# A change to a kernel

A Trainium2 kernel in raw Bass. Each change is traced through the code before it is run; then its result is given, and at the end why.

## The inputs

From the reference program:

~~~python
kernel_name = 'mk_prb_d1_jaxref_r8_c9dc63'
_drawn_inputs = setup_inputs
def setup_inputs(seed: int=0):
    np.random.seed(seed)
    _w = jnp.asarray
    def _L0_attn_setup():
        import jax, jax.numpy as jnp
        import numpy as np
        HEADS = 16
        SCALE = 8.0
        EPS = 1e-12
        def _l2norm(t):
            n = jnp.sqrt(jnp.sum(t * t, axis=-1, keepdims=True))
            return t / jnp.maximum(n, EPS)
        key = jax.random.key(seed)
        k0, k1, k2, k3, k4 = jax.random.split(key, 5)
        b, n, d = (1, 512, 128)
        w_scale = 1.0 / np.sqrt(d)
        return {'x': jax.random.normal(k0, (b, n, d), dtype=jnp.float32), 'Wq': jax.random.normal(k1, (d, d), dtype=jnp.float32) * w_scale, 'Wk': jax.random.normal(k2, (d, d), dtype=jnp.float32) * w_scale, 'Wv': jax.random.normal(k3, (d, d), dtype=jnp.float32) * w_scale, 'Wo': jax.random.normal(k4, (d, d), dtype=jnp.float32) * w_scale}
    _L0_attn_in = _L0_attn_setup()
    def _L0_ffn_setup():
        import jax, jax.numpy as jnp
        import numpy as np
        B, S, H, M, E, K = (4, 256, 128, 512, 8, 2)
        key = jax.random.key(seed)
        ks = jax.random.split(key, 6)
        x = jax.random.normal(ks[0], (B, S, H), dtype=jnp.float32)
        Wr = jax.random.normal(ks[1], (E, H), dtype=jnp.float32) * (1.0 / np.sqrt(H))
        W1 = jax.random.normal(ks[2], (E, M, H), dtype=jnp.float32) * np.sqrt(2.0 / (H + M))
        b1 = jax.random.normal(ks[3], (E, M), dtype=jnp.float32) * 1e-06
        W2 = jax.random.normal(ks[4], (E, H, M), dtype=jnp.float32) * np.sqrt(2.0 / (H + M))
        b2 = jax.random.normal(ks[5], (E, H), dtype=jnp.float32) * 1e-06
        return {'x': x, 'Wr': Wr, 'W1': W1, 'b1': b1, 'W2': W2, 'b2': b2}
    _L0_ffn_in = _L0_ffn_setup()
    _d = {'L0_attn_x': _L0_attn_in['x'], 'L0_attn_Wq': _L0_attn_in['Wq'], 'L0_attn_Wk': _L0_attn_in['Wk'], 'L0_attn_Wv': _L0_attn_in['Wv'], 'L0_attn_Wo': _L0_attn_in['Wo'], 'L0_ffn_Wr': _L0_ffn_in['Wr'], 'L0_ffn_W1': _L0_ffn_in['W1'], 'L0_ffn_b1': _L0_ffn_in['b1'], 'L0_ffn_W2': _L0_ffn_in['W2'], 'L0_ffn_b2': _L0_ffn_in['b2']}
    _x0 = _d['L0_attn_x']
    _d['L0_attn_x'] = jax.random.normal(jax.random.fold_in(jax.random.key(seed), 1), (16, 512, 128), dtype=_x0.dtype)
    del _x0
    return _d
def setup_inputs(seed=0):
    import zlib
    import numpy as np
    out = dict(_drawn_inputs(seed))
    spreads = {}
    factors = {}
    for name, (base, spread) in spreads.items():
        noise = np.random.default_rng([zlib.crc32(name.encode()), seed]).standard_normal(out[name].shape)
        drawn = base * np.exp(spread * noise) if base else spread * noise
        out[name] = jnp.asarray(drawn.astype(out[name].dtype))
    for name, factor in factors.items():
        out[name] = (out[name] * factor).astype(out[name].dtype)
    return out
~~~

## The kernel

This version passes the check below. Parts that the changes do not touch are left out, as marked.

~~~python
from contextlib import ExitStack
import concourse.bass as bass
from concourse import mybir
P = 128
ALU = mybir.AluOpType
ACT = mybir.ActivationFunctionType
AX = mybir.AxisListType
F32 = mybir.dt.float32
F16 = mybir.dt.float16
I32 = mybir.dt.int32
def build(nc, x, Wq, Wk, Wv, Wo, Wr, W1, b1, W2_, b2, out):
    NB, N, D = x.shape
    E, M, _ = W1.shape
    H, DH = 16, D // 16
    TB = N // P
    T = NB * TB
    QH, NQ = 4, H // 4
    MC = M // P
    TOPK = 2
# ... lines 20 to 24 left out
    HALF = NB // 2
    EARLY = (TOPK * HALF * N - E * (FT - 1) + FT - 1) // FT
    COVER = (TOPK * HALF * N + E * (FT - 1)) // FT
    BACK0 = COVER + 7
    MOVES = TB * TOPK
    SCALE, NORM_EPS, LN_EPS = 8.0, 1e-12, 1e-5
    UP = 64.0
    NQK = 2 * H
    WV0, WEND = E + 2 * D, E + 3 * D
    B1C, W2C, B2C = M, M + MC, 2 * M + MC
    WX = B2C + D
# ... lines 36 to 41 left out
    VW = 2 * DH + 2
    with ExitStack() as ctx:
# ... lines 44 to 53 left out
        xn_rows = dram("xn_rows", [NB, N, D])
        xn_cols = dram("xn_cols", [NB, D, N])
        slot_x = dram("slot_x", [SLOTS + E * FT, D])
        slot_y = dram("slot_y", [SLOTS, D])
        identf = sb("identf", [P, P])
        identh = sb("identh", [P, P], F16)
        before = sb("before", [P, P], F16)
        ones = sb("ones", [P, P], F16)
        causal = sb("causal", [P, P])
        zeros = sb("zeros", [P, D])
# ... lines 64 to 67 left out
        wo = sb("wo", [P, D])
        wexp = sb("wexp", [P, E, WX])
        b1n = sb("b1n", [E * MC, P])
        acc = sb("acc", [P, T, D])
        xs = sb("xs", [P, 2, 2, TB, D])
# ... lines 73 to 76 left out
        xns = sb("xns", [P, 2, TB, D])
# ... lines 78 to 85 left out
        sq = flat_prob[:, 2 * M:2 * M + 2 * TB * 2 * D].rearrange("p (s t c) -> p s t c", s=2, t=TB)
# ... lines 87 to 113 left out
        qn = sb("qn", [P, NQK, DH])
        dup = sb("dup", [P, TB, 2, H, 4 * DH], F16)
        qks = sb("qks", [P, 2, 2, NQ, N], F16)
        v = sb("v", [P, 2, TB * H, VW])
# ... lines 118 to 124 left out
        rows = sb("rows", [P, 2, TOPK, TB, D])
# ... lines 126 to 137 left out
        assert 2 * MC * FT + 2 * WX <= UN * UW and D == P and NB * TB * E == 512
        psum = ctx.enter_context(nc.psum_tensor("psum", [P, 8, 512], F32))
        score = [psum[:, 2 * s:2 * s + 2, :].rearrange("p a b -> p (a b)") for s in range(2)]
        ps_o, ps_pa, ps_pc = psum[:, 4, :], psum[:, 5, :], psum[:, 7, :]
        ps_pick = psum[:, 6, 3 * D:3 * D + FFN_TILES]
# ... lines 143 to 154 left out
        pick_ready, picked, plan_ready = sems("pick_ready picked plan_ready")
        xt_in, proj_done, rn_done, qn_done, proj_evac = sems("xt_in proj_done rn_done qn_done proj_evac")
# ... lines 157 to 159 left out
        pv_done, o_evac, otr_done = sems("pv_done o_evac otr_done")
        rs_done, norm_done, ontr_done, ot_ready = sems("rs_done norm_done ontr_done ot_ready")
        outp_done, added, idx_ready, combined, stored = sems("outp_done added idx_ready combined stored")
# ... lines 163 to 166 left out
        def some(count):
            return not isinstance(count, int) or count > 0
        def counted_by(eng, count):
            return count if isinstance(count, int) else eng.to_reg(count)
        def known(i, value):
            return isinstance(i, int) and i == value
# ... lines 173 to 188 left out
        def attention(eng, body, between):
            for b in range(3):
                body(b, b % 2)
            with eng.Fori(1, HALF // 2 - 1) as i:
                body(2 * i + 1, 1)
                body(2 * i + 2, 0)
            body(HALF - 1, 1)
            between()
            body(HALF, 0, second=True)
            with eng.Fori(HALF // 2, NB // 2 - 2) as i:
                body(2 * i + 1, 1, second=True)
                body(2 * i + 2, 0, second=True)
            body(NB - 3, 1, second=True)
            body(NB - 2, 0, second=True)
            body(NB - 1, 1, second=True, last=True)
# ... lines 204 to 212 left out
        def _(sp):
# ... lines 214 to 240 left out
            sp.dma_start(wall[:, E:E + D], Wq).then_inc(w_in, 16)
            sp.dma_start(wall[:, E + D:WV0], Wk).then_inc(w_in, 16)
# ... lines 243 to 254 left out
            b2_all = b2.rearrange("e d -> (e d)").rearrange("(a e d) -> a e d", a=1, e=E).broadcast_to([P, E, D])
# ... lines 256 to 258 left out
            nothing = zeros[:].rearrange("p (a d) -> p a d", a=1).broadcast_to([P, SLOTS // P - TOPK * T, D])
# ... lines 260 to 264 left out
            def load_rows(m, j):
                if some(8 * MOVES * (m - j)):
                    sp.wait_ge(moved[j], 8 * MOVES * (m - j))
# ... lines 268 to 272 left out
            def turn_qk(b, t, par):
                tiles, units = counted_by(sp, TB * b + t + 1), counted_by(sp, UN * NQ * (b - 1))
# ... lines 275 to 285 left out
            for e in range(E):
                k = sp.value_load(last_i[0:1, e:e + 1], min_val=0, max_val=FFN_TILES + E - 1)
                nothing = zeros[:].rearrange("p (a d) -> p a d", a=1).broadcast_to([P, FJ, D])
# ... lines 289 to 293 left out
            def store_out(m):
                sp.wait_ge(added, m + 1)
                sp.dma_start(batch_rows(out, m), acc[:, at(TB * m, TB), :]).then_inc(stored, 16)
            def body(b, par, second=False, last=False):
                if not last:
                    for t in range(TB):
                        turn_qk(b + 1, t, 1 - par)
                if not (last or known(b, HALF - 1)):
                    if not known(b, NB - 2):
                        load_xt(b + 2)
                if not second:
                    if not known(b, 0):
                        load_rows(b + 1, 1 - par)
                else:
                    if not known(b, HALF):
                        count = counted_by(sp, MOVES * (b - 1))
                        sp.wait_ge(made, 1)
                        sp.wait_ge(combined, count)
                        store_out(b - HALF - 1)
# ... lines 313 to 320 left out
            def between():
                for j in range(2):
                    sp.wait_ge(moved[j], 8 * MOVES * HALF)
                for k in range(3):
                    load_tile(k, k % 2)
                load_rows(HALF + 1, 1)
                def step(k, s):
                    if isinstance(k, int) and k + 3 == EARLY:
                        for j in range(2):
                            sp.wait_ge(moved[j], 8 * MOVES * NB)
# ... lines 331 to 334 left out
                    if known(k, 3):
                        load_xt(HALF + 1)
                    if isinstance(k, int) and k < 4:
                        load_acc(T // 2 + T // 8 * k, T // 8)
                    if isinstance(k, int) and k % 3 == 1 and HALF + 1 + k // 3 < NB and k > 3:
                        load_rows(HALF + 1 + k // 3, (HALF + 1 + k // 3) % 2)
# ... lines 341 to 349 left out
            sp.wait_ge(combined, MOVES * NB)
# ... lines 351 to 354 left out
        def _(pool):
# ... lines 356 to 379 left out
            pool.memset(v[:, :, :, DH:DH + 1], 1.0)
# ... lines 381 to 387 left out
            def sum_squares(i):
                for s in range(2):
                    b = 2 * i + s
                    src = sq[:, s].rearrange("p t (h d) -> p t h d", d=DH)
# ... lines 392 to 411 left out
            def move(m, j, o, back, early=False):
                if o == 0:
                    before_it = 8 * MOVES * ((NB + m if back else m) - j)
                    if some(before_it):
                        pool.wait_ge(moved[j], before_it)
# ... lines 417 to 420 left out
                    if back:
                        count = counted_by(pool, MOVES * (m - 1))
# ... lines 423 to 450 left out
            def body(b, par, second=False, last=False):
                if known(b, HALF):
                    for s in range(2):
                        pool.wait_ge(y_out[s], 16 * ((FFN_TILES + 1 - s) // 2))
                for w in range(NQ):
                    n = NQ * b + w
                    for half in range(2):
# ... lines 458 to 469 left out
                        if last:
                            order = [0, 1], [2, 3], [4, 5], [6, 7], [], [], [], []
                        for o in order[slot]:
                            move(b, par, o, second)
            def between():
                with pool.Fori(HALF // 2, NB // 2) as i:
                    for j in range(2):
                        for o in range(MOVES):
# ... lines 478 to 480 left out
                for j in range(2):
                    for o in range(MOVES):
                        move(j, j, o, True, early=True)
                with pool.Fori(1, HALF // 2) as i:
                    for j in range(2):
                        for o in range(MOVES):
# ... lines 487 to 489 left out
        def _(act):
# ... lines 491 to 502 left out
                        .then_inc(sq_ready, 1)
            def roots(i):
                for s in range(2):
                    act.wait_ge(ss_ready, 2 * i + s + 1)
                    act.activation(norms[:, at(TB * (2 * i + s), TB), :], sums[:, s], ACT.Sqrt, scale=1.0 / UP ** 2)\
                        .then_inc(norms_ready, 1)
            def step(i, par, j):
                for s in range(2):
                    act.wait_ge(tr_done, 2 * i + s + 1)
                    if some(16 * j):
                        act.wait_ge(cols_out[par][s], 16 * j)
                        act.wait_ge(joint_done, TB * (2 * i + s - 3))
                    act.copy(xts[:, par, s], psum[:, s, :]).then_inc(xts_ready, 1)
                if not known(i, 0):
                    squares(i - 1, 0)
                if not known(i, NB // 2 - 1):
                    deviation(i + 1)
                if not known(i, 0):
                    squares(i - 1, 1)
                if not (known(i, 0) or known(i, 1)):
                    roots(i - 2)
                for k in range(2):
                    act.wait_ge(wtr_done, 2 * i + k + 1)
                    w = wexp[:, at(i), k * W2C:k * W2C + M]
                    act.copy(w, psum[:, 6 + k, :].rearrange("p (a m) -> p a m", a=1)).then_inc(wt_ready, 1)
            deviation(0)
            stage_a(act, step)
            for s in range(2):
                squares(NB // 2 - 1, s)
            roots(NB // 2 - 2)
            roots(NB // 2 - 1)
            def copy_o(k):
                act.wait_ge(pv_done, 2 * k + 2)
                if some(k):
                    act.wait_ge(otr_done, k)
                act.copy(osb, ps_o).then_inc(o_evac, 1)
            def body(b, par, second=False, last=False):
                for q in range(NQ):
                    n = NQ * b + q
                    for u in range(UN):
                        act.wait_ge(scored, UN * n + u + 1)
                        if u == 0:
                            if some(n - 1):
# ... lines 546 to 552 stand in the diff
                    if c % 2 == 0:
                        act.wait_ge(hid_done, 2 * k + c // 2 + 1)
                    if c == 0:
                        if some(k - 1):
                            act.wait_ge(y_done, k - 1)
                    act.activation(hs[:, s, c, :], psum[:, 2 * s + c // 2, (c % 2) * FT:(c % 2 + 1) * FT],
                                   ACT.Gelu, bias=ws[:, s, B1C + c:B1C + c + 1]).then_inc(gelu_done, 1)
            def between():
                copy_o(2 * HALF - 1)
                act.wait_ge(selected, T // ST)
                act.activation(gapx[:, 0, :], gap[:], ACT.Exp).then_inc(gap_exp, 1)
                expert_tiles(act, gelus)
            attention(act, body, between)
            copy_o(2 * NB - 1)
        @block.tensor
        def _(pe):
            pe.wait_ge(made, 2)
            def joint(i, par):
                for s in range(2):
                    pe.wait_ge(xts_ready, 2 * i + s + 1)
                    for t in range(TB):
                        tile = TB * (2 * i + s) + t
                        if some(tile - TB + 1):
                            pe.wait_ge(sq_ready, tile - TB + 1)
                        pe.matmul(psum[:, 2 + t, 0:WV0], xts[:, par, s, t * P:(t + 1) * P], wall[:, 0:WV0],
                                  start=True, stop=True).then_inc(joint_done, 1)
            def step(i, par, j):
                for s in range(2):
                    pe.wait_ge(xn_ready, 2 * i + s + 1)
                    if some(2 * i + s - 1):
                        pe.wait_ge(xts_ready, 2 * i + s - 1)
                    for t in range(TB):
                        mm = pe.transpose(psum[:, s, t * P:(t + 1) * P], xns[:, s, t, :], identf[:])
                    mm.then_inc(tr_done, 1)
                if known(i, 1):
                    pe.wait_ge(w_in, 48)
                if not known(i, 0):
                    joint(i - 1, 1 - par)
                pe.wait_ge(wn_in, 32 * (i + 1))
                if some(2 * i):
                    pe.wait_ge(wt_ready, 2 * i)
                for c in range(MC):
                    mm = pe.transpose(psum[:, 6, c * P:(c + 1) * P], w1n[:, c, :], identf[:])
# ... lines 596 to 600 left out
            def project(b, t):
                tile = TB * b + t
                if t == 0:
                    pe.wait_ge(xt_in, 16 * (b + 1))
                    if some(b - 2):
                        pe.wait_ge(added, b - 2)
                if not known(b, 0):
                    pe.wait_ge(proj_evac, tile - 1)
                bank = psum[:, t, :] if known(b, 0) else psum[:, 5 + t % 2, :]
                pe.matmul(bank[:, 0:3 * D], xt[:, t * P:(t + 1) * P], wall[:, E:WEND],
                          start=True, stop=True).then_inc(proj_done, 1)
            pairs = [v[:, i].rearrange("p (m j) x -> p m (j x)", j=2) for i in range(2)]
            def scores(b, par, w, u):
                n = NQ * b + w
                if w == 0 and u == 0:
                    for t in range(TB):
                        pe.wait_ge(qk_turned[t], 16 * (b + 1))
                if some(UN * n + u - 1):
                    pe.wait_ge(exp_done, UN * n + u - 1)
                s = score[(w + u) % 2]
                q = 2 * (w // 2) + u // 2
                if u == 4:
                    parts = [(2 * (w // 2) + ch, 2, ch * 2 * P, 2 * P, 2 * P) for ch in range(2)]
                elif u % 2 == 0:
                    parts = [(q, 0, 0, 0, N)]
                else:
                    parts = [(q, 1, P, P, N - P), (q, 3, 0, 3 * P, P)]
                for q, kt, col, first, cols in parts:
                    for r in range(2):
                        g = 64 * r + 32 * (w % 2)
                        mm = pe.matmul(s[:, r * N + col:r * N + col + cols], qks[g:g + 32, par, 1, q, kt * P:(kt + 1) * P],
                                       qks[g:g + 32, par, 0, q, first:first + cols], start=True, stop=True)
                mm.then_inc(scored, 1)
            def weigh(b, par, w, parts):
                n, odd = NQ * b + w, w % 2
                for i in parts:
                    kt, slot, col, first, cols = PARTS[i]
                    if i == 0:
                        if not odd and some(2 * b + w // 2):
                            pe.wait_ge(o_evac, 2 * b + w // 2)
                        pe.wait_ge(exp_done, UN * n + 3)
                    if i == 1:
                        pe.wait_ge(masked, 3 * n + 2)
                    if i == 2:
                        pe.wait_ge(masked, 3 * n + 3)
                    if i == 4:
                        pe.wait_ge(masked2, n + 1)
                    for g in range(QH):
                        ch, r = g // 2, g % 2
                        u = slot if slot == 4 else slot + 2 * ch
                        c = r * N + col + (ch * cols if slot == 4 else 0)
                        pair = QH * (w // 2) + g
                        lhs = pairs[par][:, kt * H // 2 + pair, odd * (DH + 1):odd * (DH + 1) + VW]
                        mm = pe.matmul(ps_o[32 * g:32 * g + VW, first:first + cols], lhs,
                                       prob[:, w % 2, KEPT[u], c:c + cols], start=(i == 0 and not odd),
                                       stop=(i == 4 and odd == 1), skip_group_check=True)
                if parts[-1] == 4:
                    mm.then_inc(pv_done, 1)
            def turn_o(k):
                pe.wait_ge(o_evac, k + 1)
                for t in range(TB):
                    mm = pe.transpose(ps_pc[:, t * P:(t + 1) * P], osb[:, t * P:(t + 1) * P], identf[:])
                mm.then_inc(otr_done, 1)
            def turn_on(b):
                pe.wait_ge(norm_done, 2 * (b + 1))
# ... lines 666 to 668 left out
            def out_project(b, projected):
                pe.wait_ge(ot_ready, b + 1)
                pe.wait_ge(proj_evac, projected)
                for t in range(TB):
                    mm = pe.matmul(ps_pa[:, t * D:(t + 1) * D], ot[:, t * P:(t + 1) * P], wo[:],
                                   start=True, stop=True)
                mm.then_inc(outp_done, 1)
            pe.wait_ge(wv_in, 32)
            pe.wait_ge(xts_ready, NB)
            project(0, 0)
            project(0, 1)
            joint(NB // 2 - 1, 1)
            pe.wait_ge(sq_ready, T)
            project(0, 2)
            project(0, 3)
            pe.wait_ge(b1_in, 16)
            pe.wait_ge(wt_ready, 2 * (NB // 2))
            pe.transpose(psum[:, 6, 0:E * MC], b1n[:], identf[0:E * MC, 0:E * MC]).then_inc(btr_done, 1)
            pe.wait_ge(selected, T // ST)
            flat_both = both[:].rearrange("p t e -> p (t e)")
            for c in range(T * E // P):
                mm = pe.matmul(ps_o[:, c * P:(c + 1) * P], flat_both[:, c * P:(c + 1) * P], ones[:],
                               start=True, stop=True)
            mm.then_inc(counted, 1)
            pe.wait_ge(totals_read, 1)
            pe.wait_ge(later_ready, 1)
            for c in range(T * E // P):
                mm = pe.matmul(ps_o[:, E:2 * E], totals[:, c, :], residue[:], start=(c == 0), stop=(c == T * E // P - 1))
            for c in range(T * E // P // 2):
                mm = pe.matmul(ps_o[:, 0:E], totals[:, c, :], residue[:], start=(c == 0),
                               stop=(c == T * E // P // 2 - 1))
            mm.then_inc(counted, 1)
            pe.matmul(ps_pc, before[:], flat_both, start=True, stop=False)
            for c in range(T * E // P):
                mm = pe.matmul(ps_pc, totals[:, c, :], later[:, c].rearrange("p t e -> p (t e)"),
                               start=False, stop=(c == T * E // P - 1))
            mm.then_inc(placed, 1)
            pe.wait_ge(bt_ready, 1)
            pe.wait_ge(proj_evac, TB)
            def body(b, par, second=False, last=False):
                if known(b, HALF):
                    pe.wait_ge(gelu_done, MC * FFN_TILES)
                    pe.wait_ge(ys_ready, FFN_TILES)
                for w in range(NQ):
# ... lines 713 to 728 stand in the diff
                        pe.matmul(ps_pick, pick[:], identh[:, 0:FFN_TILES], start=True, stop=True).then_inc(picked, 1)
                    scores(b, par, w, 1)
                    if weighs:
                        if w == 1:
                            pe.wait_ge(proj_evac, TB * (b + 1))
                            if known(b, 0):
                                pe.wait_ge(routed, 1)
                        weigh(*before_this, [0])
# ... lines 737 to 762 stand in the diff
                pe.wait_ge(proj_evac, TB * (HALF + 1))
                pe.wait_ge(norm_done, 2 * HALF - 1)
                pe.wait_ge(added, HALF - 1)
                def turn_x(k, s):
                    pe.wait_ge(xg_in[s], 8 * (k - s) + 16)
                    if some(k - 1):
                        pe.wait_ge(xgt_ready, k - 1)
                    for j in range(FJ):
                        mm = pe.transpose(psum[:, 4 + s, j * P:(j + 1) * P], xg[:, s, j, :], identf[:])
                    mm.then_inc(xgtr_done, 1)
                def hidden(k, s):
                    pe.wait_ge(xgt_ready, k + 1)
                    pe.wait_ge(w1_ready, k + 1)
                    if some(MC * (k - 1)):
                        pe.wait_ge(gelu_done, MC * (k - 1))
                    for c in range(MC):
                        mm = pe.matmul(psum[:, 2 * s + c // 2, (c % 2) * FT:(c % 2 + 1) * FT],
                                       ws[:, s, c * P:(c + 1) * P], xgt[:, s, :], start=True, stop=True)
                        if c % 2:
                            mm.then_inc(hid_done, 1)
                def outputs(k, s):
                    pe.wait_ge(w2_ready, k + 1)
                    pe.wait_ge(gelu_done, MC * (k + 1))
                    if some(k - 1):
                        pe.wait_ge(ys_ready, k - 1)
                    for j in range(FJ):
                        for c in range(MC):
                            mm = pe.matmul(psum[:, 6 + s, j * D:(j + 1) * D], hs[:, s, c, j * P:(j + 1) * P],
                                           ws[:, s, W2C + c * D:W2C + (c + 1) * D],
                                           start=(c == 0), stop=(c == MC - 1))
                    mm.then_inc(y_done, 1)
                turn_x(0, 0)
                def step(k, s):
                    if not isinstance(k, int) or k + 1 < FFN_TILES:
                        turn_x(k + 1, 1 - s)
                    hidden(k, s)
                    if not known(k, 0):
                        outputs(k - 1, 1 - s)
                expert_tiles(pe, step)
                outputs(FFN_TILES - 1, (FFN_TILES - 1) % 2)
            attention(pe, body, between)
            weigh(NB - 1, 1, NQ - 1, range(5))
            pe.wait_ge(norm_done, 2 * NB - 1)
            turn_o(2 * NB - 1)
            turn_on(NB - 1)
            pe.wait_ge(added, NB - 1)
            out_project(NB - 1, TB * NB)
        @block.vector
        def _(dve):
# ... lines 812 to 867 left out
                    if some(2 * i + s - 1):
                        dve.wait_ge(xn_ready, 2 * i + s - 1)
                    dve.reciprocal(rstd[:, s], std[:, s]).then_inc(rstd_ready, 1)
                    dve.wait_ge(rstd_ready, 2 * i + s + 1)
                    if some(2 * i + s - 1):
                        dve.wait_ge(tr_done, 2 * i + s - 1)
                    if some(16 * i):
                        dve.wait_ge(rows_out[s], 16 * i)
                    for t in range(TB):
                        ins = dve.tensor_scalar(xns[:, s, t, :], xs[:, par, s, t, :], mv[:, s, t, 0:1],
                                                rstd[:, s, t:t + 1], ALU.subtract, ALU.mult)
                    ins.then_inc(xn_ready, 1)
            def step(i, par, j):
                normalise(i, par)
                if not known(i, NB // 2 - 1):
                    statistics(i + 1, 1 - par, j + par)
                if known(i, 3):
                    dve.wait_ge(made, 3)
                if par == 1 and not known(i, 1):
                    select(j - 1, 0)
                if par == 0 and not (known(i, 0) or known(i, 2)):
                    select(j - 2, 1)
            statistics(0, 0, 0)
            dve.wait_ge(made, 2)
            dve.tensor_reduce(mark[:, 0, :], identf[:].rearrange("p (j e) -> p e j", e=E), AX.X, ALU.add)\
                .then_inc(residue_ready, 1)
            dve.wait_ge(residue_ready, 1)
            dve.tensor_copy(residue[:], mark[:, 0, :]).then_inc(residue_ready, 1)
            stage_a(dve, step)
            steps = NB
            def next_step():
                nonlocal steps
                steps += 1
                return steps
            def scale_of(b):
                if some(TB * b):
                    dve.wait_ge(qn_done, TB * b)
                dve.tensor_scalar(rnb[:], norms[:, at(TB * b, TB), :], NORM_EPS / UP, None, ALU.max)\
                    .then_inc(rn_done, 1)
                dve.wait_ge(rn_done, 2 * b + 1)
                dve.reciprocal(rnb[:], rnb[:]).then_inc(rn_done, 1)
            def prepare(b, par, t):
# ... lines 910 to 917 stand in the diff
                if some(b):
                    dve.wait_ge(qk_turned[t], 16 * b)
                bank = psum[:, t, :] if known(b, 0) else psum[:, 5 + t % 2, :]
# ... lines 921 to 928 stand in the diff
                def twice(ap):
                    return ap.rearrange("p h (a d) -> p h a d", a=1).broadcast_to([P, H, 2, DH])
                q32, k32 = twice(qn[:, 0:H, :]), twice(qn[:, H:NQK, :])
                dve.tensor_copy(q_to[:, :, :, 0, :], q32)
                dve.tensor_copy(k_to[:, :, 0, :, :], k32).then_inc(hi_done, 1)
# ... lines 934 to 939 stand in the diff
            prepare(0, 0, 0)
            prepare(0, 0, 1)
            for c in range(TOPK):
                select(T // ST - 1, c)
            dve.wait_ge(btr_done, 1)
            dve.tensor_copy(wexp[:, :, B1C:W2C], psum[:, 6, 0:E * MC].rearrange("p (e c) -> p e c", e=E))\
                .then_inc(bt_ready, 1)
            dve.wait_ge(counted, 1)
            dve.tensor_copy(totals.rearrange("p c n -> p (c n)"), ps_o).then_inc(totals_read, 1)
            for t in range(2, TB):
                prepare(0, 0, t)
            dve.wait_ge(counted, 2)
            def stepped(ins):
                ins.then_inc(r_step, 1)
                dve.wait_ge(r_step, next_step())
            stepped(dve.tensor_copy(counts[:], ps_o[:, 0:2 * E].rearrange("p (c e) -> p c e", c=2)))
            dve.tensor_copy(cnti[:, 0], counts[:, 0])
            stepped(dve.tensor_scalar(cnti[:, 1:3], counts[:], float(FT - 1), None, ALU.add))
            stepped(dve.tensor_scalar(cnti[:], cnti[:], FSH, FSH, ALU.logical_shift_right, ALU.logical_shift_left))
            stepped(dve.tensor_copy(upto[:, 1:4], cnti[:]))
            sizes = cnt[:, 1, :, E:]
            stepped(dve.tensor_tensor(sizes, upto[:, 1:4], upto[:, 0:3], ALU.subtract))
            level, shift = 1, 1
            while shift < E:
                stepped(dve.tensor_tensor(cnt[:, level + 1, :, E:], cnt[:, level, :, E:],
                                          cnt[:, level, :, E - shift:2 * E - shift], ALU.add))
                level, shift = level + 1, 2 * shift
            running = cnt[:, level, :, E:]
            whole, part = running[:, 0, E - 1:E], running[:, 1, E - 1:E]
            dve.tensor_copy(ends[:, 0], running[:, 0])
            dve.tensor_scalar(ends[:, 1], running[:, 1], whole, None, ALU.add)
            stepped(dve.tensor_scalar(ends[:, 2], running[:, 2], whole, part, ALU.add, ALU.add))
            dve.tensor_tensor(begins[:], ends[:], sizes, ALU.subtract)
            dve.tensor_scalar(lastf[:, 1], counts[:, 1], 0.0, None, ALU.is_gt)
            dve.tensor_scalar(mark[:, 0, :], sizes[:, 1], 0.0, None, ALU.is_gt)
            dve.tensor_scalar(mark[:, 1, :], sizes[:, 2], 0.0, None, ALU.is_gt)
            stepped(dve.tensor_tensor(lastf[:, 0], ends[:, 1], ends[:, 0], ALU.subtract))
            dve.tensor_tensor(begins[:], begins[:], upto[:, 0:3], ALU.subtract)
            stepped(dve.tensor_tensor(lastf[:, 0], lastf[:, 0], mark[:, 0, :], ALU.mult))
            dve.tensor_tensor(jumps[:], begins[:, 1:3], begins[:, 0:2], ALU.subtract)
            stepped(dve.tensor_tensor(lastf[:, 0], lastf[:, 0], ends[:, 0], ALU.add))
            stepped(dve.tensor_tensor(lastf[:, 2], ends[:, 2], lastf[:, 0], ALU.subtract))
# ... lines 982 to 1015 left out
            def write_plan():
                dve.wait_ge(picked, 1)
                dve.tensor_copy(tile_i[:], ps_pick).then_inc(plan_ready, 1)
            def mask2(n, q):
                dve.wait_ge(exp_done, UN * (n + 1))
                p = prob[:, q % 2, QH, :].rearrange("p (g c) -> p g c", g=QH)[:, :, 0:P]
                dve.tensor_tensor(p, p, causal[:].rearrange("p (a c) -> p a c", a=1).broadcast_to([P, QH, P]), ALU.mult)\
                    .then_inc(masked2, 1)
            def divide(k, half):
                dve.wait_ge(otr_done, k + 1)
                o = ps_pc.rearrange("p (t c x) -> p t c x", t=TB, c=QH)
                if some(k):
                    dve.wait_ge(norm_done, k)
                dve.reciprocal(rs[:], o[:, :, :, DH:VW:DH + 1]).then_inc(rs_done, 1)
                dve.wait_ge(rs_done, k + 1)
                to = on.rearrange("p t (h c j d) -> p t h c j d", h=2, c=QH, j=2)[:, :, half]
                dve.tensor_tensor(to, o[:, :, :, 0:VW].rearrange("p t c (j y) -> p t c j y", j=2)[:, :, :, :, 0:DH],
                                  rs[:].rearrange("p t c (j a) -> p t c j a", a=1).broadcast_to([P, TB, QH, 2, DH]),
                                  ALU.mult).then_inc(norm_done, 1)
            def add_attention(b, combines):
                dve.wait_ge(outp_done, b + 1)
                if some(combines):
                    dve.wait_ge(combined, combines)
                if known(b, 0):
                    dve.wait_ge(acc_in, 16)
                a = acc[:, at(TB * b, TB), :]
                dve.tensor_tensor(a, ps_pa.rearrange("p (t d) -> p t d", t=TB), a, ALU.add).then_inc(added, 1)
            def combine(m, j, part):
                for o in part:
                    c, t = o // TB, o % TB
                    if o == part[0]:
                        count = counted_by(dve, 8 * MOVES * (NB + m - j) + 16 * MOVES)
                        dve.wait_ge(made, 1)
                        dve.wait_ge(moved[j], count)
                    if c:
                        count = counted_by(dve, MOVES * m + o - TB + 1)
                        dve.wait_ge(made, 1)
                        dve.wait_ge(combined, count)
                    a = acc[:, at(TB * m + t), :]
                    r = rows[:, j, c, t:t + 1, :]
                    dve.scalar_tensor_tensor(out=a, in0=r, scalar=gate[:, c, at(TB * m + t)], in1=a,
                                             op0=ALU.mult, op1=ALU.add).then_inc(combined, 1)
# ... lines 1058 to 1091 stand in the diff
                        pick_tiles()
                    if known(b, 1) and w == 1:
                        write_plan()
            def between():
                mask2(NQ * HALF - 1, NQ - 1)
                dve.wait_ge(gap_exp, 1)
                dve.tensor_scalar(gapx[:, 1], gapx[:, 0], 1.0, None, ALU.add).then_inc(r_step, 1)
                dve.wait_ge(r_step, next_step())
                dve.reciprocal(gate[:, 0], gapx[:, 1]).then_inc(r_step, 1)
                dve.wait_ge(r_step, next_step())
                dve.tensor_tensor(gate[:, 1], gate[:, 0], gapx[:, 0], ALU.mult).then_inc(r_step, 1)
                dve.wait_ge(r_step, next_step())
                dve.wait_ge(b2_in, 16)
                dve.wait_ge(bt_ready, 1)
                dve.wait_ge(wt_ready, 2 * (NB // 2))
                dve.wait_ge(pv_done, NQ * HALF - 1)
                def copy_w1(k, s):
                    e = dve.value_load(tile_i[0:1, at(k)], min_val=0, max_val=E - 1)
                    if some(k - 1):
                        dve.wait_ge(hid_done, 2 * (k - 1))
                        dve.wait_ge(gelu_done, MC * (k - 1))
                    dve.tensor_copy(ws[:, s:s + 1, 0:W2C], wexp[:, at(e), 0:W2C]).then_inc(w1_ready, 1)
                    return e
                def copy_w2(k, s, e):
                    if some(k - 1):
                        dve.wait_ge(y_done, k - 1)
                        dve.wait_ge(ys_ready, k - 1)
                    dve.tensor_copy(ws[:, s:s + 1, W2C:WX], wexp[:, at(e), W2C:WX]).then_inc(w2_ready, 1)
                def copy_x(k, s):
                    dve.wait_ge(xgtr_done, k + 1)
                    if some(2 * (k - 1)):
                        dve.wait_ge(hid_done, 2 * (k - 1))
                    dve.tensor_copy(xgt[:, s, :], psum[:, 4 + s, 0:FT]).then_inc(xgt_ready, 1)
                def copy_y(k, s):
                    dve.wait_ge(y_done, k + 1)
                    if some(8 * (k - s)):
                        dve.wait_ge(y_out[s], 8 * (k - s))
                    bias = ws[:, s:s + 1, B2C:WX].broadcast_to([P, FJ, D])
                    dve.tensor_tensor(ys[:, s], psum[:, 6 + s, 0:FT].rearrange("p (j d) -> p j d", j=FJ), bias, ALU.add)\
                        .then_inc(ys_ready, 1)
                e = copy_w1(0, 0)
                copy_w2(0, 0, e)
# ... lines 1134 to 1148 left out
                dve.wait_ge(added, HALF - 1)
                with dve.Fori(0, HALF // 2) as i:
                    for h in range(6):
                        step(BACK0 + 6 * i + h, h % 2)
                        combine(2 * i + h // 3, h // 3, [(0, 1, 2), (3, 4, 5), (6, 7)][h % 3])
                for k in range(BACK0 + 3 * HALF, FFN_TILES):
# ... lines 1155 to 1158 left out
            n = NQ * NB
            mask2(n - 1, NQ - 1)
# ... lines 1161 to 1163 left out
            dve.tensor_copy(ot, ps_pc).then_inc(ot_ready, 1)
            add_attention(NB - 1, MOVES * NB)
# ... lines 1166 to 1182 left out
~~~

## The check

Each version is built for the chip and then run in the instruction-level simulator with its race detector on. The run must end, and the outputs must be finite and agree with the reference within bounds. A version can fail by a data race, a semaphore race, a deadlock, NaN or inf, wrong values, a read of memory that it has not written, or a refusal by the build. The simulator fills memory that was never written with NaN and refuses most reads of bytes that still belong to an earlier tile. The race detector takes semaphore waits and drains, with what follows from them, as order. Queue order serves between TensorE's matmuls and transposes, except in the row-tile case below; on another engine it does not order a compute instruction's write after an earlier compute instruction's read, whatever the distance. It also counts as data races, when nothing orders them, two engines on one PSUM bank and 32-partition quadrant, reads included; two matmuls from different row tiles of one tiling mode into one bank and quadrant; and two Pool instructions in which different Q7 cores both read or both write the same 16 partitions, the cores being counted from each operand's start partition. A wait on an engine's compute instruction covers its earlier compute instructions. Most reads of SBUF or PSUM bytes last written under another tensor's name are refused, padding included.

## Change 1, to the kernel above

~~~diff
--- before.py
+++ after.py
@@ -546,7 +546,7 @@
                                 act.wait_ge(pv_done, n - 1)
                         act.activation(prob[:, q % 2, KEPT[u], :], score[(q + u) % 2], ACT.Exp,
                                        scale=SCALE / UP ** 2).then_inc(exp_done, 1)
-                        if u == 3 and q % 2 == 0 and not (q == 0 and (known(b, 0) or known(b, HALF))):
+                        if u == 3 + q // 2 and q % 2 == 0 and not (q == 0 and (known(b, 0) or known(b, HALF))):
                             copy_o(2 * b + q // 2 - 1)
             def gelus(k, s):
                 for c in range(MC):
@@ -713,16 +713,16 @@
                     weighs = not (w == 0 and (known(b, 0) or known(b, HALF)))
                     before_this = (b, par, w - 1) if w else (b - 1, 1 - par, NQ - 1)
                     scores(b, par, w, 0)
-                    if w == 1 and not known(b, 0):
+                    if w == 0 and not last:
+                        project(b + 1, 0)
+                    elif w == 1 and not known(b, 0):
                         if some(2 * b - 1):
                             pe.wait_ge(norm_done, 2 * b - 1)
                         turn_o(2 * b - 1)
-                    elif w == 3:
-                        if some(2 * b):
-                            pe.wait_ge(norm_done, 2 * b)
-                        if some(b):
-                            pe.wait_ge(ot_ready, b)
-                        turn_o(2 * b)
+                    elif w == 2 and not last:
+                        project(b + 1, 2)
+                    elif w == 3 and not known(b, 0):
+                        out_project(b - 1, TB * (b + 1) if last else TB * (b + 2) - 1)
                     if known(b, 1) and w == 2:
                         pe.wait_ge(pick_ready, 1)
                         pe.wait_ge(proj_evac, TB * (b + 1) + 2)
@@ -737,26 +737,26 @@
                     scores(b, par, w, 2)
                     if weighs:
                         weigh(*before_this, [1, 2])
-                    if not last:
-                        if w == 1:
-                            project(b + 1, 1)
-                        elif w == 2:
-                            if known(b, 1):
-                                pe.wait_ge(plan_ready, 1)
-                            project(b + 1, 3)
-                    if w == 3 and not known(b, 0):
-                        out_project(b - 1, TB * (b + 1) if last else TB * (b + 2))
                     scores(b, par, w, 3)
-                    if weighs:
+                    if w == 2 and not last:
+                        if known(b, 1):
+                            pe.wait_ge(plan_ready, 1)
+                        project(b + 1, 3)
+                    elif weighs:
                         weigh(*before_this, [3, 4])
-                    if w == 1 and not known(b, 0):
+                    scores(b, par, w, 4)
+                    if w == 0 and not last:
+                        project(b + 1, 1)
+                    elif w == 1 and not known(b, 0):
                         turn_on(b - 1)
-                    scores(b, par, w, 4)
-                    if not last:
-                        if w == 0:
-                            project(b + 1, 0)
-                        elif w == 1:
-                            project(b + 1, 2)
+                    elif w == 2 and not last:
+                        weigh(*before_this, [3, 4])
+                    elif w == 3:
+                        if some(2 * b):
+                            pe.wait_ge(norm_done, 2 * b)
+                        if some(b):
+                            pe.wait_ge(ot_ready, b)
+                        turn_o(2 * b)
             def between():
                 weigh(HALF - 1, 1, NQ - 1, range(5))
                 pe.wait_ge(o_evac, 2 * HALF)
@@ -910,8 +910,6 @@
                 tile = TB * b + t
                 if t == 0:
                     dve.wait_ge(rn_done, 2 * b + 2)
-                    if some(NQ * (b - 1)):
-                        dve.wait_ge(pv_done, NQ * (b - 1))
                 dve.wait_ge(proj_done, tile + 1)
                 if some(tile):
                     dve.wait_ge(dup_done, tile)
@@ -921,8 +919,6 @@
                 scale = rnb[:, t, :].rearrange("p (h a) -> p h a", a=1).broadcast_to([P, NQK, DH])
                 dve.tensor_tensor(qn[:], bank[:, 0:2 * D].rearrange("p (h d) -> p h d", d=DH), scale, ALU.mult)\
                     .then_inc(qn_done, 1)
-                dve.tensor_copy(v[:, par, t * H:(t + 1) * H, 0:DH], bank[:, 2 * D:3 * D].rearrange("p (h d) -> p h d", d=DH))\
-                    .then_inc(proj_evac, 1)
                 dve.wait_ge(qn_done, tile + 1)
                 q_to = dup[:, t, 0].rearrange("p h (a b d) -> p h a b d", a=2, b=2)
                 k_to = dup[:, t, 1].rearrange("p h (a b d) -> p h a b d", a=2, b=2)
@@ -934,6 +930,10 @@
                 dve.wait_ge(hi_done, tile + 1)
                 dve.tensor_tensor(q_to[:, :, :, 1, :], q32, q_to[:, :, :, 0, :], ALU.subtract)
                 dve.tensor_tensor(k_to[:, :, 1, :, :], k32, k_to[:, :, 0, :, :], ALU.subtract).then_inc(dup_done, 1)
+                if t == 0 and some(NQ * (b - 1)):
+                    dve.wait_ge(pv_done, NQ * (b - 1))
+                dve.tensor_copy(v[:, par, t * H:(t + 1) * H, 0:DH], bank[:, 2 * D:3 * D].rearrange("p (h d) -> p h d", d=DH))\
+                    .then_inc(proj_evac, 1)
             select(T // ST - 2, 1)
             dve.wait_ge(norms_ready, 1)
             scale_of(0)
@@ -1058,34 +1058,43 @@
             def body(b, par, second=False, last=False):
                 for w in range(NQ):
                     n = NQ * b + w
-                    if not (w == 0 and (known(b, 0) or known(b, HALF))):
-                        mask2(n - 1, (w - 1) % NQ)
                     if w == 0:
                         if not last:
                             scale_of(b + 1)
+                        if not (known(b, 0) or known(b, HALF)):
+                            mask2(n - 1, NQ - 1)
+                        if not last:
                             prepare(b + 1, 1 - par, 0)
                     elif w == 1:
+                        if not last:
+                            prepare(b + 1, 1 - par, 1)
+                        mask2(n - 1, 0)
                         if not known(b, 0):
                             divide(2 * b - 1, 1)
-                        if not last:
-                            prepare(b + 1, 1 - par, 1)
+                    elif w == 2:
                         if not known(b, 0):
                             dve.wait_ge(ontr_done, b)
                             if some(b - 1):
                                 dve.wait_ge(outp_done, b - 1)
                             dve.tensor_copy(ot, ps_pc).then_inc(ot_ready, 1)
-                    elif w == 2:
                         if not last:
                             prepare(b + 1, 1 - par, 2)
+                        mask2(n - 1, 1)
+                    else:
+                        if not last:
                             prepare(b + 1, 1 - par, 3)
-                    else:
+                        if not known(b, 0):
+                            before_it = MOVES * b if known(b, HALF) else MOVES * b - MOVES // 2
+                            add_attention(b - 1, before_it if second else 0)
+                        mask2(n - 1, 2)
+                    if second and not known(b, HALF) and w in (1, 3):
+                        if w == 3:
+                            dve.wait_ge(added, b)
+                        combine(b - 1, 1 - par, range(MOVES // 4 * (w - 1), MOVES // 4 * (w + 1)))
+                    if w == 3:
                         if some(b):
                             dve.wait_ge(ontr_done, b)
                         divide(2 * b, 0)
-                        if not known(b, 0):
-                            add_attention(b - 1, MOVES * b if second else 0)
-                    if second and not known(b, HALF) and w in (1, 2):
-                        combine(b - 1, 1 - par, range(MOVES // 2 * (w - 1), MOVES // 2 * w))
                     if last and w == 3:
                         combine(b, par, range(MOVES))
                     if known(b, 0) and w == 3:
~~~

### Trace

1. The hunks in order.
- ACT `copy_o`: for q=2 it moves from after u=3 to after u=4 (bank 4, `osb`, `pv_done`, `otr_done`, `o_evac`).
- PE slot 0: w0 `project(b+1,0)`, w1 `turn_o(2b-1)`, w2 `project(b+1,2)`, w3 `out_project(b-1)` with one evacuation fewer (banks 5, 7).
- PE later slots: `project(b+1,1)` ends w0, `turn_on` ends w1, `project(b+1,3)` precedes scores 4 of w2 with weigh [3,4] after them, `turn_o(2b)` ends w3 (banks 4, 6, 7).
- `prepare`: the `pv_done` wait and the `v` copy with `proj_evac` move to the end.
- DVE body: reordered masks, prepares, divides, `add_attention` and `combine`, with new counts on `combined` and `added`.

2. `copy_o`, q=2. `copy_o(2b)` waits `pv_done` 4b+2, the weigh of n=4b+1, which PE now finishes after scores 4 of w2. Can ACT block the scores PE needs first? ACT has done exp u=4 before this wait, and every score of w2 is issued before weigh [3,4]. No cycle. At q=0, u stays 3: `copy_o(2b-1)` needs `pv_done` 4b, from weigh [3,4] in w0 before scores 4. Its `otr_done` 2b-1 comes from the previous w3. The next bank 4 group, n=4b+2, waits `o_evac` 2b+1, so it cannot meet ACT's read. For b=0, `copy_o(0)` needs `pv_done` 2, given in w2.

3. Bank 5. Its cycle is project 0, project 2, out_project. `project(b+1,0)` waits `added` b-1, covering `add_attention(b-2)`, which read the previous out_project. `project(b+1,2)` waits `proj_evac` 4(b+1)+1, covering t=0. `out_project` waits `TB * (b + 2) - 1` = 4(b+1)+3. At b=1 that is 11: tiles 0 to 10, and tile 10 is t=2 of batch 2. Tile 11 lies in bank 6, so the smaller count suffices. On `last` nothing newer exists and 4(b+1) covers all.

4. Bank 6. `project(b+1,1)` waits 4(b+1), all of batch b. `project(b+1,3)` waits 4(b+1)+2, covering t=1. At b=1 the pick matmul waits `proj_evac` 10, covering tile 9, and `project(2,3)` waits `plan_ready`. Can DVE wait in `write_plan` while PE waits on it? DVE does prepare(2,1), mask2(4) and divide(1) before `write_plan`. PE's pick needs evacuation 10 and the project in front of it needs 9. Both exist. `pick_ready` comes from `pick_tiles`, called under an earlier condition.

5. Bank 7. In w1, `turn_o(2b-1)` waits `norm_done` 2b-1; divide(2b-1) gives `norm_done` 2b; `turn_on(b-1)` waits that. The `ot` copy gives `ot_ready` b, and `turn_o(2b)` waits both `norm_done` 2b and `ot_ready` b. The next `turn_o(2b+1)` waits `norm_done` 2b+1, given by divide(2b). Each writer follows the preceding reader. In b=0, `turn_o(0)` has no such waits, but PE waited `routed` in w1, ahead of it; the routing reads themselves are in left-out lines.

6. `prepare`. `proj_evac` now sits on the last read of the bank; the `qn` read is earlier on DVE, and a wait covers earlier instructions. The overwritten `v[:, par]` was last read by batch b'-2, and for b'=b+1 the wait is `pv_done` 4b, its last weigh. Tiles 1 to 3 follow that wait on the same queue. Was the former early wait guarding anything else? `qn` is guarded by `dup_done`, `dup` by `qk_turned`, `rnb` by `qn_done`. PE's weigh of batch b waits `proj_evac` 4(b+1) in w1, so it sees all of `v`.

7. Deadlock by hand, middle trip b=3. DVE w0: scale_of(4), mask2(11) waits exp 60, then prepare(4,0), whose last wait is `pv_done` 12. PE w0 issues project(4,0), then weigh(11) with `masked2` 12, already given ahead of that wait. DVE w1: prepare(4,1) needs the project after scores 4 of w0; ACT's copy_o(5) before exp 4 needs `pv_done` 12. It closes. DVE w1 then masks n=12, which PE w1 weigh needs, then divides 5 after turn_o in slot 0. DVE w2 waits `ontr_done` 3 from the end of PE w1. prepare(4,2) has its matmul in slot 0 of w2, and mask2(13) follows, before PE's late weigh. DVE w3: prepare(4,3) has its matmul before scores 4 of w2; `add_attention(2)` needs out_project in slot 0 of w3, which needs only evacuation 19 and `ot_ready` 3. Then mask2(14) lets weigh(14) go, then turn_o(6) and divide(6). No cycle.

8. Is `on` or `ot` overwritten early? divide(2b) waits `ontr_done` b. divide(2b-1) writes the other half, after DVE waited `ontr_done` b-1 in the preceding body. The `ot` copy waits `outp_done` b-1, the previous reader.

9. `combine`. MOVES is 8, so w1 takes range(0,4) and w3 range(4,8). In body b, 8(b-1) combines are complete at entry and 8b-4 after w1. `add_attention(b-1)` waits 8b-4: exactly the four c=0 writes of batch b-1. For b=HALF it waits 8·HALF, left by the loop in `between`. At b=HALF+1 the count is 8·HALF+4, matching w1. Then `dve.wait_ge(added, b)` orders the c=1 read-modify-writes after the addition. The c=1 wait for o=4 is 8(b-1)+1, already met. Inside `Fori` the count is an expression like the others passed to `wait_ge`.

10. Readers of `acc` and `rows`. `added` no longer means a second-half batch is finished. SP's printed stores wait `combined` 8(b-1) and store batch b-HALF-1, complete long before. The final stores follow `combined, MOVES * NB`. Some store lines are left out and are not judged. Pool's back moves wait `combined` 8(m-1), now reached in w3 of body m-1; the combines there need only moves of batch m-2, so Pool and DVE do not wait on each other.

11. Edges. Body HALF-1 leaves `added` HALF-1, `norm_done` 2·HALF-1 and `proj_evac` 4(HALF+1), what `between` waits. Body HALF's earlier projects into banks 5 and 6 come after PE's waits for all `gelu_done` and `ys_ready`; bank 5's expert reads were waited as `xgt_ready` by `hidden`. In the last body no projects run, and w2 takes weigh [3,4] by the `elif`, once. SP's turn of tile 3 waits on a later DVE step, but PE needs it only in the next body, and no step in w3 waits on that SP work. DVE's combine of batch 15 needs Pool moves gated by `combined` 112, reached in body 14.

12. No fault was found. The riskiest access is the attention addition between the two combine halves, closed by 8b-4 on `combined` and by `dve.wait_ge(added, b)`; next is bank 5, closed by `TB * (b + 2) - 1`. The forecast is a pass, with remaining doubt in the left-out store lines.

Verdict before the run: it passes the check (chance of passing: 87 in 100).

### Result

The version passed the check. It also gave the right result on a Trainium2 chip.

## Why change 1 passed

A near version deadlocked:

~~~text
DeadlockException: Deadlock detected!
simulate(): machine quiescent with 24 timeline(s) still parked — deadlock:
  Core 0: DVE waits for an instruction of its own.
  The program has branches, so an instruction said to be still to come may never run.
  Core 0: DVE is stuck at I-9639 (TensorTensor, kernel.py:1042): combined (Sem175) is 68 and must be >= 72. DVE I-9556 (TensorScalarPtr, kernel.py:1056) adds 1 on each pass of its loop, and DVE is stuck in that loop at I-9639; 47 more instructions would add to it.
  Core 0: PL is stuck at I-2132 (TensorScalarAffineSelect, kernel.py:444): exp_done (Sem162) is 199 and must be >= 202. ACT I-3413 (Activation, kernel.py:54
~~~

From that version to this one:

~~~diff
--- before.py
+++ after.py
@@ -1085,7 +1085,10 @@
                             prepare(b + 1, 1 - par, 3)
                         if not known(b, 0):
-                            add_attention(b - 1, MOVES * b if second else 0)
+                            before_it = MOVES * b if known(b, HALF) else MOVES * b - MOVES // 2
+                            add_attention(b - 1, before_it if second else 0)
                         mask2(n - 1, 2)
                     if second and not known(b, HALF) and w in (1, 3):
+                        if w == 3:
+                            dve.wait_ge(added, b)
                         combine(b - 1, 1 - par, range(MOVES // 4 * (w - 1), MOVES // 4 * (w + 1)))
                     if w == 3:
~~~

The tightest place is `add_attention(b - 1, ...)` in w == 3 of the second half, now between the two halves of `combine(b - 1, ...)`. The message shows `combined` at 68 with 72 required. With NB = 16, HALF = 8 and MOVES = 8, that is b = 9. The count is 64 on entry to the body, and the w == 1 combine adds 4. The near version waited `MOVES * b` = 72, but the four missing increments come from the w == 3 combine, later on the same DVE queue. DVE therefore waits for its own instruction. The other parked timelines follow likely from this, such as Pool at `exp_done` 199 of 202.

This version waits `MOVES * b - MOVES // 2` = 68, exactly the c = 0 adds of that batch. At b = HALF no combine stands in the body and the loop in `between` left 64, so `MOVES * b` is right there.

The smaller count alone would leave the c = 1 combines unordered after the attention add on the same `acc` rows. `dve.wait_ge(added, b)` orders them. A version with the smaller count alone was not run. The rule is from the code and the message: a wait cannot be met by increments issued behind it on the same in-order queue.

The trace in hindsight. Step 9 decided it. It recounted `combined` as 8b-4 after w1, took the separate count at HALF, and named the `added` wait. These are the added lines of the near diff, and its 68 against 72 confirms the arithmetic.

Step 2 is false for the last body: "every score of w2 is issued before weigh [3,4]". With `last` set, the `elif weighs` branch issues [3,4] before scores 4, as step 11 says. No harm follows, since those weighs do not need exp 4.

Steps 5 and 10 rested partly on left-out lines, the routing reads and some stores. The pass settles both for the simulator, and the chip run gave the right result.

To carry over. When an accumulation is moved between two halves of a counted loop on the same engine, recount its wait from the increments already issued ahead of it, including the first trip that has no loop, and check that the later half waits for the moved write.
